# A change to a kernel

A Trainium2 kernel in raw Bass. Each change is traced through the code before it is run; then its result is given, and at the end why.

## The inputs

From the reference program:

~~~python
kernel_name = 'mk_vit_tower_d2_tok_img1024_r4_329e6b'
~~~

The reference program's inputs, by name, type and shape:

~~~text
x: float32 [32, 3, 96, 96]
L0_tok_ln1_g: float32 [768]
L0_tok_ln1_b: float32 [768]
L0_tok_W_proj: float32 [768, 256]
L0_tok_b_proj: float32 [256]
L0_tok_ln2_g: float32 [256]
L0_tok_ln2_b: float32 [256]
L0_tok_cls_token: float32 [1, 1, 256]
L0_tok_pos_emb: float32 [1, 37, 256]
L0_attn_W_Q: float32 [256, 256]
L0_attn_W_K: float32 [256, 256]
L0_attn_W_V: float32 [256, 256]
L0_attn_W_O: float32 [256, 256]
L0_attn_q_ln_w: float32 [16]
L0_attn_q_ln_b: float32 [16]
L0_attn_k_ln_w: float32 [16]
L0_attn_k_ln_b: float32 [16]
L0_attn_sparse_W_V: float32 [16, 16, 128]
L0_attn_sparse_W_O: float32 [16, 128, 16]
L0_ffn_gate_w: float32 [256, 8]
L0_ffn_w1: float32 [8, 256, 1024]
L0_ffn_b1: float32 [8, 1024]
L0_ffn_w2: float32 [8, 1024, 256]
L0_ffn_b2: float32 [8, 256]
L1_attn_W_DQ: float32 [256, 32]
L1_attn_b_DQ: float32 [32]
L1_attn_W_UQ: float32 [32, 1024]
L1_attn_b_UQ: float32 [1024]
L1_attn_W_DKV: float32 [256, 32]
L1_attn_b_DKV: float32 [32]
L1_attn_W_UK: float32 [32, 1024]
L1_attn_b_UK: float32 [1024]
L1_attn_W_UV: float32 [32, 1024]
L1_attn_b_UV: float32 [1024]
L1_attn_W_QR: float32 [32, 256]
L1_attn_b_QR: float32 [256]
L1_attn_W_KR: float32 [256, 32]
L1_attn_b_KR: float32 [32]
L1_attn_W_O: float32 [1024, 256]
L1_attn_b_O: float32 [256]
L1_ffn_router_w: float32 [16, 256]
L1_ffn_gate_up_proj: float32 [16, 256, 512]
L1_ffn_down_proj: float32 [16, 256, 256]
L1_ffn_shared_gate_w: float32 [1024, 256]
L1_ffn_shared_up_w: float32 [1024, 256]
L1_ffn_shared_down_w: float32 [256, 1024]
~~~

## The kernel

This version passes the check below. Parts that the changes do not touch are left out, as marked.

~~~python
import concourse.bass as bass
from concourse import mybir
from contextlib import ExitStack
F32 = mybir.dt.float32
BF16 = mybir.dt.bfloat16
I32 = mybir.dt.int32
U32 = mybir.dt.uint32
ALU = mybir.AluOpType
ACT = mybir.ActivationFunctionType
AX = mybir.AxisListType
P = 128
B, C, HW, PS = 32, 3, 96, 16
G = HW // PS
ED = 256
# ... lines 15 to 18 left out
S = NP + 1
TOK = B * S
NT = 10
QP = 64
PATCH_TILES = NT - 1
PAIRS = B // 2
# ... lines 25 to 29 left out
H1, DK, DC = 8, 128, 32
E1, FF1, SF = 16, 256, 1024
NU0, NU1 = (TOK + E0 * (UNIT0 - 1)) // UNIT0, (TOK + E1 * (UNIT1 - 1)) // UNIT1
NT0, NT1 = NU0 // UNITS0, NU1 // UNITS1
# ... lines 34 to 40 left out
        assert self.n in (0, self.per), (self.n, self.per)
        self.base, self.n = i * self.per + self.start, 0
    def did(self, ins):
        ins.then_inc(self.sem, 1)
        self.n += 1
    def wait(self):
        self.engine.wait_ge(self.sem, self.base + self.n)
def pipelined(engine, n, *stages):
    longest = max(delay for _, delay in stages)
    def step(at, r=None):
# ... lines 51 to 57 left out
    for at in range(2 * first):
# ... lines 59 to 62 left out
    for at in range(2 * (n // 2), n + longest):
# ... lines 64 to 66 left out
    for at in range(n + longest):
# ... lines 68 to 71 left out
def vit_tower(nc, a, out):
    ctx = ExitStack()
    with ctx:
# ... lines 75 to 86 left out
        xn = sb("xn", [P, NT, ED])
# ... lines 88 to 92 left out
        ones_col = sb("ones_col", [P, 1])
        ones_row = sb("ones_row", [1, P])
        before = sb("before", [P, P], BF16)
# ... lines 96 to 123 left out
        iota_p = sb("iota_p", [P, 1])
# ... lines 125 to 127 left out
        of_tile = sb("of_tile", [P, NT, NT0])
        token_of = sb("token_of", [P, NT, 2, NT0], BF16)
# ... lines 130 to 145 left out
        keyT = sb("keyT", [P, H1 // 2, P])
        valO = sb("valO", [P, 2, ED])
        bias_o = sb("bias_o", [P, ED])
        KB = 256
        R1, R2, R3, RE = 0, 64 * KB, 96 * KB, 156 * KB
        arena = sb("arena", [P, RE])
        arena_ap = arena[:, :]
        class Area:
            def __init__(self, start, end):
                self.next, self.end = start, end
            def take(self, *shape):
                n = 1
                for x in shape:
                    n *= x
                v = arena_ap[:, self.next:self.next + n]
                self.next += n
                assert self.next <= self.end, (self.next, self.end)
                if len(shape) == 1:
                    return v
                names = "abcd"[:len(shape)]
                return v.rearrange(f"p ({' '.join(names)}) -> p {' '.join(names)}",
                                   **{c: s for c, s in zip(names, shape)})
# ... lines 168 to 171 left out
        wx = Area(R2 - 8 * KB, R2)
        qT, kT, vT, woe = (wx.take(KC, ED) for _ in range(4))
        wx = Area(R1 + 52 * KB, R2 - 8 * KB)
        woT = wx.take(KC, ED)
        tiled_v, tiled_o, blockM = (wx.take(P) for _ in range(3))
        prep = Area(R2, R3)
        wq_raw, wk_raw, wv_raw, wo_raw = (prep.take(KC, ED) for _ in range(4))
        late = Area(R3 + 32 * KB, RE)
# ... lines 180 to 193 stand in the diff
        x_a = emb.take(C, PS, HW)
        sparse_v = emb.take(16, P)
# ... lines 196 to 200 left out
        emb1 = Area(R1, R2 - 8 * KB)
# ... lines 202 to 207 left out
        pos_rows, added_rows = xn[:, NT - 2, :], xn[:, NT - 1, :]
        at0 = Area(R3, R3 + 32 * KB)
# ... lines 210 to 214 left out
        at0 = Area(R3 + 32 * KB, RE)
# ... lines 216 to 225 left out
        moe = Area(R3 + 32 * KB, RE)
        experts0 = rings(moe, FF0, FF0 // P)
        at1 = Area(R3, R3 + 32 * KB)
        lat_u = at1.take(B, QP)
        lat_k = at1.take(B * S + QP - S)
        keys = at1.take(H1 // 2, B * S)
        at1 = Area(R2, R3)
        ctx1T = at1.take(2, NT * P)
        lat_v = at1.take(2, 2, 2 * DC)
# ... lines 235 to 238 left out
        sh = Area(RE - 24 * KB, RE)
# ... lines 240 to 242 left out
        sh = Area(R3, RE - 24 * KB)
        sT = sh.take(SF // P, 512)
        sg = sh.take(2, 512)
        scratch1 = sh.next
        experts1 = rings(sh, 2 * FF1, FF1 // P)
        spare_down = sh.take(2, FF1 // P * ED)
        columns = xn.rearrange("p t e -> p (t e)")
# ... lines 250 to 339 left out
        def arrived(engine, name, n=None):
            engine.wait_ge(load_sem[name], 16 * (len(loads[name]) if n is None else n))
        (prep_zeroed, consts_ready, averages_ready, prep_mm, prep_out, tiled_ready, ln1_stats, ln1_sd,
         ln1_turned, ln1_columns, laid, patch_mm, patchT_ready, z_mm, z_taken, ln2_stats, ln2_sd, rows_added, added_stored, embedded,
         ln_stats, ln_sd, nmr_ready, xn_ready, xT_mm, xT_ready,
         qk_mm, sq_ready, var_mm, log_ready, inverse_ready, late_stats, qk_norm, khead_ready, at0_zeroed,
         v_mm, v_ready, q_ready, k_ready, s_mm, s_taken, p_exp, h_loaded, t_mm, pT_ready, c_mm,
         c_norm, heads_mm, yT_ready, o_mm, o_taken,
# ... lines 348 to 351 left out
         prep_zeroed consts_ready averages_ready prep_mm prep_out tiled_ready ln1_stats ln1_sd
         ln1_turned ln1_columns laid patch_mm patchT_ready z_mm z_taken ln2_stats ln2_sd rows_added added_stored embedded
         ln_stats ln_sd nmr_ready xn_ready xT_mm xT_ready
         qk_mm sq_ready var_mm log_ready inverse_ready late_stats qk_norm khead_ready at0_zeroed
         v_mm v_ready q_ready k_ready s_mm s_taken p_exp h_loaded t_mm pT_ready c_mm
         c_norm heads_mm yT_ready o_mm o_taken
# ... lines 358 to 379 left out
        rows_stored, columns_ready, token_mm, token_at_ready = [sem(n) for n in """
         rows_stored columns_ready token_mm token_at_ready""".split()]
        below_ready = sem("below_ready")
        QK = [(which, (c,), n) for n in range(2) for which in range(2) for c in range(KC)] + [
            (which, (0, 1), 2) for which in range(2)]
        def qk_columns(v):
# ... lines 386 to 392 stand in the diff
        def prep_bank(n):
            if FIRST <= n < REST:
                return 2 + n % 2
            return 7 if n < 0 or n % 2 == 0 else 6 if n < FIRST else 4
# ... lines 397 to 411 left out
        LAID = [PATCHES.index((c, t, 2)) for t in (0, G) for c in range(C)] + [len(PATCHES)]
# ... lines 413 to 418 left out
                ("tile", 8), ("latents", 4), ("keys", 8), ("keys", 10)]
        def keys_before(pair):
            return 4 if 2 * pair + 1 < 13 else 8 if 2 * pair + 1 < 26 else 12
# ... lines 422 to 434 stand in the diff
                    engine.dma_start(dst, src).then_inc(load_sem[name], 16)
        block = ctx.enter_context(nc.Block())
        @block.sync
        def _(sp):
            load(sp, "proj", slice(0, 2))
            load(sp, "x_a0", slice(0, 2))
            load(sp, "sparse")
            load(sp, "x_a1", slice(0, 2))
            load(sp, "x_a2")
            load(sp, "x_b")
            sp.wait_ge(rows_added, 1)
            sp.dma_start(added, added_rows[0:S, :]).then_inc(added_stored, 16)
            load(sp, "attn0")
            sp.wait_ge(prep_zeroed, 1)
            sp.wait_ge(added_stored, 16)
            load(sp, "pos")
            load(sp, "small")
            zx = sorted_x1.rearrange("(n p) e -> p n e", p=P)
            for n in range(0, NT1, 8):
                m = min(8, NT1 - n)
                sp.dma_start(zx[:, n:n + m, :], zero.rearrange("p (o e) -> p o e", o=1).broadcast_to((P, m, ED)))\
                  .then_inc(zero_stored, 16)
            load(sp, "w2", slice(1, E0 // 2))
# ... lines 458 to 469 left out
            load(sp, "w1", slice(0, E0 // 2))
            sp.wait_ge(qk_norm, len(QK))
            load(sp, "w1", slice(E0 // 2, E0 - 2))
            sp.wait_ge(prep_out, prep_done(FIRST - 1))
            load(sp, "w1", slice(E0 - 2, E0 - 1))
            load(sp, "w2", slice(0, 1))
            def store_context(i):
                sp.wait_ge(c_norm, i + 1)
# ... lines 478 to 489 left out
            for i in range(PAIRS + 1):
                if i == PAIRS - 1:
                    sp.wait_ge(s_mm, PAIRS)
                    load(sp, "attn1a")
                if i < PAIRS:
                    store_context(i)
                if i:
# ... lines 497 to 503 stand in the diff
                def front(i, s, k):
                    sp.wait_ge(rows_mm[1], i)
                    sp.dma_start(rows_in[1][:, s:s + 1, :], xs[:, bass.ds(i, 1), :]).then_inc(rows_loaded[1][s], 16)
                sp.wait_ge(scattered, 16 * NT)
                pipelined(sp, NT1, (front, 0))
            def b2_rows(i, s, k):
                if i == 0:
                    sp.wait_ge(prep_mm, 1 + len(PREP))
                if i >= 2:
                    sp.wait_ge(y_stored[0][s], 16 * k)
                for q in range(UNITS0):
                    u = UNITS0 * i + q
                    e = sp.value_load(tile_e[0:1, 0, u:u + 1], min_val=0, max_val=E0 - 1)
                    sp.dma_start(rows_out[0][UNIT0 * q:UNIT0 * q + UNIT0, s, :],
                                 a["L0_ffn_b2"][bass.ds(e, 1), :].broadcast_to((UNIT0, ED))).then_inc(b2_loaded[s], 16)
# ... lines 519 to 521 left out
            load(sp, "shared_g")
            load(sp, "shared_up")
            for landed in gathered:
                sp.wait_ge(landed, 2 * 16)
            load(sp, "shared_d")
            load(sp, "gate_up", slice(0, GATE_UP_LATE[0]))
            sp.wait_ge(w_mm, 8)
            load(sp, "gate_up", slice(*GATE_UP_LATE))
            sp.wait_ge(w_mm, 12)
            load(sp, "gate_up", slice(GATE_UP_LATE[1], E1))
            sp.wait_ge(o1_mm, NT)
            load(sp, "down")
# ... lines 534 to 542 left out
        def _(pool):
            ch = Chain(pool, sem("pool_chain"))
# ... lines 545 to 547 left out
            def select(v, pattern, op, fill, base, mult):
                ch.did(pool.affine_select(out=v, in_=v, pattern=pattern, compare_op=op, fill=fill, base=base,
                                          channel_multiplier=mult))
# ... lines 551 to 569 left out
            pool.sem_inc(consts_ready, 1)
            ch.did(pool.iota(iota_j[:], pattern=[[1, P]], base=P * NT0, channel_multiplier=0,
                             allow_small_or_imprecise_dtypes=True))
            ch.did(pool.iota(iota_p[:], pattern=[[0, 1]], base=0, channel_multiplier=1,
                             allow_small_or_imprecise_dtypes=True))
            ch.did(pool.memset(ones_col[:], 1.0))
            pool.memset(ones_row[:], 1.0).then_inc(consts_ready, 1)
            pool.wait_ge(ln1_columns, 1)
            arrived(pool, "proj")
            for f in range(PC):
                weights = ln1_cols[:, f // 2, 2 + f % 2:3 + f % 2].broadcast_to((P, ED))
                ch.did(pool.tensor_tensor(out=b_part if f else b_sum, in0=w_proj[:, f, :], in1=weights, op=ALU.mult))
                ch.wait()
                if f:
                    ch.did(pool.tensor_tensor(out=b_sum, in0=b_sum, in1=b_part, op=ALU.add))
                    ch.wait()
            pool.sem_inc(consts_ready, 1)
            arrived(pool, "added")
            pool.tensor_tensor(out=added_rows[0:S, :], in0=added_rows[0:S, :], in1=pos_rows[0:S, :], op=ALU.add)\
                .then_inc(rows_added, 1)
            zeroed(keyT[:], down_u[:], down_k[:], bias_u[:], bias_k[:], zero, h[:, NT - 1, :])
            ch.wait()
            for v, at in ((bias_u, DC), (bias_u, 64 + DC), (bias_k, 2 * DC)):
# ... lines 593 to 595 left out
            pool.sem_inc(prep_zeroed, 1)
# ... lines 597 to 606 left out
            pool.sem_inc(at0_zeroed, 1)
            def queries(i):
                v = qn[:, :, 2 * i:2 * i + 2, :].rearrange("p c j n -> p c (j n)")
                pool.tensor_scalar(v, v, q_w[:, 0:1], q_b[:, 0:1], ALU.mult, ALU.add).then_inc(q_ready, 1)
            def keys_of(i):
                if i >= 2:
                    pool.wait_ge(s_mm, i - 1)
                for c in range(KC):
                    pool.tensor_tensor(
                        out=k_ring[i % 2][:, c],
                        in0=kn[:, c, 2 * i:2 * i + 2, :].rearrange("p j (o n) -> p j o n", o=1)
                        .broadcast_to((P, 2, 4, S)),
                        in1=k_of[:].rearrange("p (o h q) -> p o h q", o=1, q=1).broadcast_to((P, 2, 4, S)),
                        op=ALU.mult).then_inc(k_ready, 1)
            arrived(pool, "small")
# ... lines 622 to 625 left out
            for i in range(PAIRS):
                keys_of(i)
                if i + 2 < PAIRS:
                    queries(i + 2)
            def store_tokens():
                for t in range(NT):
                    n = P if t < NT - 1 else B
                    pool.wait_ge(xn_ready, NT + t + 1)
                    pool.dma_start(rows0[P * t:P * t + n, :], xn[0:n, t, :]).then_inc(rows_stored, 16)
            def tokens_by_place():
                pool.wait_ge(below_ready, 1)
                ch.did(pool.tensor_tensor(out=of_tile[:], in0=below[:, :, 1:NT0 + 1], in1=below[:, :, 0:NT0],
                                          op=ALU.subtract))
                ch.wait()
# ... lines 640 to 647 stand in the diff
                    pool.wait_ge(rows_stored, 16 * NT)
                    pool.wait_ge(prep_mm, 1 + PREP.index("uk1") + 1)
                pool.wait_ge(rows_mm[0], i)
                pool.indirect_dma_start(
                    out=rows_in[0][:, i % 2, :], out_offset=None, in_=rows0,
                    in_offset=bass.IndirectOffsetOnAxis(ap=token_at[:, i:i + 1].bitcast(U32), axis=0))\
                    .then_inc(rows_loaded[0][i % 2], 16)
# ... lines 655 to 657 left out
            def scatter1():
                pool.wait_ge(slots_ready, 2)
                pool.wait_ge(zero_stored, 16 * ZEROS)
                for t in range(NT):
                    n = P if t < NT - 1 else B
                    pool.indirect_dma_start(
                        out=sorted_x1, out_offset=bass.IndirectOffsetOnAxis(
                            ap=slot[0:n, 1, t:t + 1].bitcast(U32), axis=0),
                        in_=xn[0:n, t, :], in_offset=None).then_inc(scattered, 16)
# ... lines 667 to 672 left out
            def gather(l):
                for s in range(2):
                    pool.wait_ge(y_stored[l][s], 16 * ((nt_of[l] + 1 - s) // 2))
                for t in range(NT):
                    n = P if t < NT - 1 else B
                    pool.indirect_dma_start(
                        out=xn[0:n, t, :], out_offset=None, in_=sorted_y[l],
                        in_offset=bass.IndirectOffsetOnAxis(ap=slot[0:n, l, t:t + 1].bitcast(U32), axis=0))\
                        .then_inc(gathered[t // 2], 16)
            store_tokens()
            tokens_by_place()
# ... lines 684 to 689 stand in the diff
            def normalise1(i):
                pool.wait_ge(p1_sum, i + 1)
                pv = p1_ring[:, i % 3, :, 0:S]
                pool.tensor_tensor(out=pv, in0=pv, in1=sm1[:, i % 3, :].rearrange("p (g o) -> p g o", o=1)
                                   .broadcast_to((P, 8, S)), op=ALU.mult).then_inc(p1_norm, 1)
            def add_bias(t):
                pool.tensor_tensor(out=h[:, t, :], in0=h[:, t, :], in1=bias_o[:], op=ALU.add).then_inc(bias_added, 1)
            pool.wait_ge(prep_out, prep_done(len(PREP) - 1))
# ... lines 698 to 700 left out
            for i in range(PAIRS):
# ... lines 702 to 708 left out
        def _(act):
            def evacuated(done, dst, src):
                act.activation(dst, src, ACT.Copy).then_inc(done, 1)
            load(act, "ln1")
            load(act, "proj", slice(2, 4))
            load(act, "x_a0", slice(2, 4))
            load(act, "added")
            load(act, "x_a1", slice(2, 4))
# ... lines 717 to 724 left out
            def prep_out_of_psum(n):
                what = PREP[n]
                if what in ("v", "mix"):
                    return
                act.wait_ge(prep_mm, n + 2)
                src = bank(prep_bank(n))
                two = lambda v: v.rearrange("p k e -> p (k e)")
                if what in ("q", "k", "woT", "woe"):
                    dst = {"q": qT, "k": kT, "woT": woT, "woe": woe}[what]
                    evacuated(prep_out, two(dst), src)
                elif what == "router":
                    evacuated(prep_out, two(routerT1[:]), src[:, 0:KC * E1])
                elif what == "b1":
                    evacuated(prep_out, two(b1T[:]), src[:, 0:E0 * FF0 // P])
                elif what in ("uk0", "uk1"):
                    m = 4 * (what == "uk1")
                    evacuated(prep_out, two(ukT[:, m:m + 4, :]), src[:, 0:4 * (DC + 1)])
                elif what in ("uq", "uv"):
                    evacuated(prep_out, two(uqT if what == "uq" else uvT), src[:, 0:H1 * (DC + 1)])
                elif what == "keyT":
                    evacuated(prep_out, keyT[0:65].rearrange("p a (r n) -> p (a r) n", r=2)[:, :, 0:DC + 1],
                              src[0:65, 0:H1 * (DC + 1)].rearrange("p (g n) -> p g n", g=H1))
                elif what == "valO":
                    evacuated(prep_out, two(valO[:]), src)
                elif what == "bias_o":
                    evacuated(prep_out, bias_o[:], src[:, 0:ED])
# ... lines 751 to 791 left out
            def xT_out(n, t):
                act.wait_ge(xT_mm, NT * n + t + 1)
# ... lines 794 to 803 left out
            act.wait_ge(prep_mm, 1)
# ... lines 805 to 851 left out
            for v in range(len(QK)):
# ... lines 853 to 857 left out
                if v == len(QK) - 2:
                    prep_out_of_psum(PREP.index("b1"))
            prep_out_of_psum(PREP.index("woT"))
            scale_keys(len(QK) - 2)
            scale_keys(len(QK) - 1)
            prep_out_of_psum(PREP.index("woe"))
            act.wait_ge(at0_zeroed, 1)
            def values(i):
# ... lines 866 to 868 left out
                for half in range(2):
                    r = slice(64 * half, 64 * half + S)
# ... lines 871 to 889 left out
            for at in range(PAIRS + DRAIN):
                if 1 <= at <= PAIRS:
# ... lines 892 to 894 left out
                if at < PAIRS:
# ... lines 896 to 902 left out
                if at == PAIRS:
# ... lines 904 to 907 left out
                if at == PAIRS + DRAIN - 2:
                    for t in range(4, 7):
                        xT_out(1, t)
                for n in PREP_AT.get(at, ()):
                    prep_out_of_psum(n)
            deviation(1, 2)
            for t in range(7, NT):
# ... lines 915 to 921 stand in the diff
            expert = {}
            def experts_of_bias(i, s, k):
                expert[i] = [act.value_load(tile_e[0:1, 0, u:u + 1], min_val=0, max_val=E0 - 1)
                             for u in range(UNITS0 * i, UNITS0 * i + UNITS0)]
            def xfront(i, s, k):
                act.wait_ge(rows_mm[0], i + 2)
# ... lines 928 to 933 stand in the diff
                for c in range(FF0 // P):
                    for q, e in enumerate(expert[i]):
                        last = act.activation(hidT[0][:, s, c, UNIT0 * q:UNIT0 * q + UNIT0],
# ... lines 937 to 1002 left out
            def values1(i):
                act.wait_ge(lv_mm, i + 1)
                for half in range(2):
                    r = slice(64 * half, 64 * half + 64)
                    act.activation(lat_v[r, i % 2, :, DC * half:DC * half + DC],
                                   bank(6)[r, 0:2 * DC].rearrange("p (j d) -> p j d", j=2), ACT.Copy).then_inc(lv_ready, 1)
# ... lines 1009 to 1080 left out
        def _(dve):
# ... lines 1082 to 1086 left out
            dve.sem_inc(hid_ready[1], 1)
# ... lines 1088 to 1116 left out
            dve.wait_ge(consts_ready, 1)
# ... lines 1118 to 1128 left out
            dve.tensor_reduce(w_sum, wg_proj.rearrange("p f e -> p e f"), axis=AX.X, op=ALU.add).then_inc(averages_ready, 1)
            dve.wait_ge(ln1_turned, 2)
            dve.scalar_tensor_tensor(out=wg_proj, in0=over(bank(5)[:, 0:ED], PC), scalar=-1.0 / PD, in1=wg_proj,
                                     op0=ALU.mult, op1=ALU.add).then_inc(averages_ready, 1)
# ... lines 1133 to 1138 left out
            def take_z(t):
                dve.wait_ge(z_mm, t + 1)
                if t == 0:
                    dve.wait_ge(ln1_sd, 1)
                    dve.wait_ge(prep_out, 1)
                if t == G:
                    dve.wait_ge(ln1_sd, 2)
                dve.scalar_tensor_tensor(out=xn[:, t, :], in0=bank(2 + t % G)[:, 0:ED], scalar=rstd[:, t:t + 1],
                                         in1=bias_z, op0=ALU.mult, op1=ALU.add).then_inc(z_taken, 1)
# ... lines 1148 to 1162 left out
            def embed(b):
# ... lines 1164 to 1173 left out
                if t1 == NT:
                    dve.sem_inc(embedded, 1)
# ... lines 1176 to 1181 left out
            def normalise(n, t0, t1):
                for t in range(t0, t1):
                    dve.tensor_scalar(xn[:, t, :], h[:, t, :], meanvar[:, t, 0:1], rstd[:, t:t + 1],
                                      ALU.subtract, ALU.mult).then_inc(xn_ready, 1)
# ... lines 1186 to 1195 left out
            def negate0(b):
# ... lines 1197 to 1199 left out
                dve.scalar_tensor_tensor(out=nmr[:, t0:t1], in0=meanvar[:, t0:t1, 0], scalar=-1.0, in1=rstd[:, t0:t1],
                                         op0=ALU.mult, op1=ALU.mult).then_inc(nmr_ready, 1)
            def take(t):
                take_z(t)
                z_stats(t)
# ... lines 1205 to 1252 left out
            def value_weights():
                dve.wait_ge(prep_mm, 1 + PREP.index("v") + 1)
# ... lines 1255 to 1261 left out
            def mixing():
                dve.wait_ge(prep_mm, 1 + MIX + 1)
                dve.scalar_tensor_tensor(out=blockM, in0=bank(7 - MIX % 2)[:, 0:P], scalar=1.0 / (P * P),
                                         in1=blk, op0=ALU.mult, op1=ALU.mult).then_inc(mixed, 1)
# ... lines 1266 to 1280 left out
            def soften(i):
# ... lines 1282 to 1287 left out
                dve.tensor_tensor(out=p_ring[:, i % 2, :, 0:S].rearrange("p (s g) n -> p s g n", s=2), in0=sc,
                                  in1=mx[:, i % 2, :].rearrange("p (s g o) -> p s g o", s=2, o=1)
                                  .broadcast_to((P, 2, 8, S)), op=ALU.subtract).then_inc(s_taken, 1)
            def contexts_out(i):
# ... lines 1292 to 1297 left out
                dve.tensor_tensor(out=ctx_ring[:, i % 2, :].rearrange("p (g d) -> p g d", d=HD0),
                                  in0=both[:, :, 0:HD0], in1=wide(sm[:, i % 2, :], HD0), op=ALU.mult).then_inc(c_norm, 1)
# ... lines 1300 to 1323 left out
            def route_top(l):
# ... lines 1325 to 1331 left out
                if l:
                    dve.sem_inc(top_ready, 1)
# ... lines 1334 to 1347 left out
                dve.sem_inc(onehot_ready, 1)
# ... lines 1349 to 1374 left out
            def columns_of_tokens():
                dve.scalar_tensor_tensor(out=below[:], in0=over(iota_e[:, 0:NT0 + 1], NT), scalar=float(P),
                                         in1=wide(slot_f[:], NT0 + 1), op0=ALU.mult, op1=ALU.is_gt).then_inc(below_ready, 1)
# ... lines 1378 to 1383 left out
                dve.tensor_tensor(out=at_column, in0=over(iota_j[:], NT), in1=wide(column[:], P), op=ALU.is_equal)\
                   .then_inc(columns_ready, 1)
            def tokens_at():
                dve.wait_ge(token_mm, 1)
                ch.did(dve.tensor_reduce(token_f[:], bank(6)[:, 0:2 * NT0].rearrange("p (c i) -> p i c", c=2), axis=AX.X,
                                         op=ALU.add))
                ch.wait()
                dve.tensor_copy(token_at[:], token_f[:]).then_inc(token_at_ready, 1)
            def route_units(l):
                E, nu = e_of[l], nu_of[l]
                tl, bs, en = tiles_e[:, 0:E], base_e[:, 0:E], end_e[:, 0:E]
                ch.did(dve.tensor_tensor(out=en, in0=bs, in1=tl, op=ALU.add))
# ... lines 1396 to 1399 left out
                ch.did(dve.tensor_reduce(tile_e_f[0:1, 0:nu], tile_cmp[l], axis=AX.X, op=ALU.add))
# ... lines 1401 to 1404 left out
                dve.sem_inc(slots_ready, 1)
            route_top(0)
            dve.wait_ge(gate_ready, 1)
            ch.did(dve.tensor_reduce(weight[:], logits[:, :, 0:E0], axis=AX.X, op=ALU.add))
# ... lines 1409 to 1416 left out
            def add_gated(src, t):
                return dve.scalar_tensor_tensor(out=h[:, t, :], in0=src, scalar=weight[:, t:t + 1],
                                                in1=h[:, t, :], op0=ALU.mult, op1=ALU.add)
            expert = {}
            def spare_of(l):
# ... lines 1422 to 1425 left out
                def body(i, s, k):
                    if i == 0:
                        arrived(dve, ("w1", "gate_up")[l])
                        dve.wait_ge((rows_stored, scattered)[l], 16 * NT)
# ... lines 1430 to 1438 left out
            def spare_w2(i):
                if i == 0:
                    arrived(dve, "w2")
# ... lines 1442 to 1444 left out
                    dve.wait_ge(y_mm[0], i + 1)
                n = FF0 // P * ED
                dve.tensor_copy(spare_out[0][i == NT0 - 1][0], w2[:, bass.ds(expert[i] * n, n)])\
                   .then_inc(spare_out_ready[0], 1)
            def take_hid0(i, s, k):
                dve.wait_ge(hidT_mm[0], i)
                for half in range(2):
                    dve.wait_ge(hid_mm[0], i * 2 + half + 1)
                    dve.tensor_copy(hid[0][:, s, 512 * half:512 * half + 512], bank(2 + half)).then_inc(hid_ready[0], 1)
            def take_y0(i, s, k):
                dve.wait_ge(y_mm[0], i + 2)
                dve.wait_ge(b2_loaded[s], 16 * UNITS0 * (k + 1))
                dve.tensor_tensor(out=rows_out[0][:, s, :], in0=rows_out[0][:, s, :], in1=bank(6)[:, 0:ED], op=ALU.add)\
# ... lines 1458 to 1465 left out
            for at in range(NT0 + 2):
# ... lines 1467 to 1471 left out
                    spares0(at, at % 2, at // 2)
                if at == NT0:
# ... lines 1474 to 1479 stand in the diff
            dve.sem_inc(at1_zeroed, 1)
            def add_experts(t0, t1):
                for t in range(t0, t1):
                    dve.wait_ge(gathered[t // 2], 2 * 16)
                    ch.did(add_gated(xn[:, t, :], t))
# ... lines 1485 to 1504 left out
            def sums1(i):
                dve.wait_ge(p1_exp, i + 1)
                ch.did(dve.tensor_reduce(sm1[:, i % 3, :], p1_ring[:, i % 3, :, 0:S], axis=AX.X, op=ALU.add))
                ch.wait()
                dve.reciprocal(sm1[:, i % 3, :], sm1[:, i % 3, :]).then_inc(p1_sum, 1)
            def add_heads1(t):
# ... lines 1511 to 1513 left out
                dve.tensor_tensor(out=h[0:m, t, :], in0=h[0:m, t, :], in1=bank(5)[0:m, 0:ED], op=ALU.add)\
                   .then_inc(o_taken, 1)
            for at in range(PAIRS + HEADS1 + 1):
                if 1 <= at <= PAIRS:
                    sums1(at - 1)
                if at < PAIRS:
# ... lines 1520 to 1529 left out
            def shared_part(v):
# ... lines 1531 to 1534 left out
                dve.tensor_tensor(out=sT[:, f, 0:n], in0=bank(up_bank(v))[:, 0:n], in1=sg[:, v % 2, 0:n],
                                  op=ALU.mult).then_inc(sT_ready, 1)
# ... lines 1537 to 1541 left out
            def shared_out(bl):
                c0, n = BLOCKS[bl]
                for t in range(c0 // P, (c0 + n + P - 1) // P):
                    m = min(P, TOK - t * P)
                    dve.wait_ge(sho_mm, t + 1)
                    dve.tensor_tensor(out=h[0:m, t, :], in0=h[0:m, t, :], in1=bank(4 + t % 4)[0:m, 0:ED], op=ALU.add)\
                       .then_inc(sho_taken, 1)
            for v in range(SF // P):
# ... lines 1550 to 1554 left out
                if v == 3:
                    dve.wait_ge(gate_ready, 2)
                    dve.wait_ge(xT_mm, 4 * NT)
                    for t in range(NT):
                        ch.did(dve.tensor_scalar(xn[:, t, :], xn[:, t, :], weight[:, t:t + 1], None, ALU.mult))
# ... lines 1560 to 1566 left out
            def take_hid1(i, s, k):
                dve.wait_ge(hidT_mm[1], i)
                dve.wait_ge(silu1, i + 1)
                dve.tensor_tensor(out=hid[1][:, s, FF1:2 * FF1], in0=bank(2 + s)[:, FF1:2 * FF1], in1=hid[1][:, s, 0:FF1],
                                  op=ALU.mult).then_inc(hid_ready[1], 1)
# ... lines 1572 to 1574 left out
            for t in range(NT):
                m = P if t < NT - 1 else B
                dve.wait_ge(gathered[t // 2], 4 * 16)
                dve.tensor_tensor(out=h[0:m, t, :], in0=h[0:m, t, :], in1=xn[0:m, t, :], op=ALU.add)\
# ... lines 1579 to 1584 left out
        def _(pe):
            def product(dst, terms):
                for n, (l, r) in enumerate(terms):
                    last = pe.matmul(dst, l, r, start=n == 0, stop=n == len(terms) - 1)
                return last
            for ahead in (*rows_mm, *hidT_mm, *y_mm):
                pe.sem_inc(ahead, 1)
            pe.wait_ge(consts_ready, 2)
            def turned(dst, src, ident_n=P):
                return pe.transpose(dst, src, ident[0:ident_n, 0:ident_n])
            def prep_step(n):
                what = PREP[n]
                if n == 0:
                    arrived(pe, "attn0")
                    pe.wait_ge(prep_zeroed, 1)
                    pe.wait_ge(averages_ready, 1)
                    pe.wait_ge(prep_out, 1)
                elif what == "uk0":
                    arrived(pe, "attn1a")
# ... lines 1604 to 1609 stand in the diff
                    u = 5 if what == "v" else 4
                    pe.wait_ge(qk_norm, u + 1)
                if n >= 2:
                    if n - 2 == MIX:
                        pe.wait_ge(mixed, 2)
                    if n - 2 == PREP.index("v"):
                        pe.wait_ge(mixed, 1)
                    pe.wait_ge(prep_out, prep_done(n - 2))
# ... lines 1618 to 1634 left out
                elif what in ("uk0", "uk1"):
                    for m in range(4):
                        hd = m + 4 * (what == "uk1")
                        last = turned(b[:, (DC + 1) * m:(DC + 1) * (m + 1)], uk_raw[0:DC + 1, DK * hd:DK * hd + DK],
                                      DC + 1)
                elif what in ("uq", "uv"):
                    w = uq_raw if what == "uq" else uv_raw
                    for hd in range(H1):
                        last = turned(b[:, (DC + 1) * hd:(DC + 1) * (hd + 1)], w[0:DC + 1, DK * hd:DK * hd + DK],
                                      DC + 1)
                elif what == "keyT":
                    pe.wait_ge(prep_out, prep_done(n - 1))
                    for hd in range(H1):
                        o = (DC + 1) * hd
                        pe.matmul(b[0:DC, o:o + DC + 1], ukT[:, hd, 0:DC], uqT[:, hd, :], start=True, stop=True)
                        pe.matmul(b[DC:2 * DC, o:o + DC + 1], qr_raw[0:DC + 1, hd, :], ident[0:DC + 1, 0:DC + 1],
                                  start=True, stop=True)
                        last = pe.matmul(b[64:65, o:o + DC + 1], ukT[:, hd, DC:DC + 1], uqT[:, hd, :],
                                         start=True, stop=True)
                elif what == "valO":
                    pe.wait_ge(prep_out, prep_done(n - 1))
                    for hd in range(H1):
                        r, half = 32 * (hd // 2), hd % 2
# ... lines 1658 to 1665 stand in the diff
                elif what == "woe":
                    pe.wait_ge(mixed, 2)
                    for m in range(KC):
                        last = pe.matmul(b[:, ED * m:ED * m + ED], blockM, woT[:, m, :], start=True, stop=True)
                last.then_inc(prep_mm, 1)
            def patches_in(u):
# ... lines 1672 to 1674 left out
                if u in LAID:
                    pe.wait_ge(laid, LAID.index(u) + (LAID_0 if u else 1))
# ... lines 1677 to 1679 left out
                for q in range(2 * m):
                    dst = bank(u % 2)[:, P * q:P * q + P]
                    chunk = slice(P * (q % 2), P * (q % 2) + P)
# ... lines 1683 to 1693 left out
            def turn_normed(n, t):
# ... lines 1695 to 1697 left out
                for k in range(KC):
                    last = turned(bank((2 if n >= 2 else 0) + t % 2)[:, P * k:P * k + P], xn[:, t, P * k:P * k + P])
                last.then_inc(xT_mm, 1)
            arrived(pe, "ln1")
# ... lines 1702 to 1708 left out
            everywhere = ones_col[:, 0:1].broadcast_to((P, P))
# ... lines 1710 to 1712 left out
            product(bank(5)[:, 0:ED], [(everywhere, w_sum)]).then_inc(ln1_turned, 1)
            patches_in(2)
            pe.wait_ge(averages_ready, 3)
            for c in range(C):
                if c == C - 1:
                    pe.wait_ge(consts_ready, 3)
                    product(bank(7)[:, 0:ED], [(everywhere, b_sum), (ones_row[0:1, :], b_proj[0:1, :])])\
                        .then_inc(prep_mm, 1)
# ... lines 1721 to 1728 left out
            pe.wait_ge(prep_out, 1)
# ... lines 1730 to 1769 left out
            pe.wait_ge(prep_out, prep_done(EARLY - 1))
# ... lines 1771 to 1795 left out
            def scores0(i):
                pe.wait_ge(q_ready, min(i + 2, PAIRS))
# ... lines 1798 to 1816 left out
            def context0(i):
                pe.wait_ge(pT_ready, i + 1)
                pe.wait_ge(v_ready, 2 * i + 2)
                if i:
                    pe.wait_ge(c_norm, i)
# ... lines 1822 to 1852 left out
            pe.wait_ge(prep_out, prep_done(FIRST - 1))
            for at in range(PAIRS + DRAIN):
                if at == 0:
                    values0(0)
                if at < PAIRS:
                    scores0(at)
                if 1 <= at <= PAIRS:
# ... lines 1860 to 1862 left out
                if 1 <= at < PAIRS:
                    values0(at)
                if 1 <= at <= PAIRS:
# ... lines 1866 to 1869 left out
                if at == PAIRS:
                    pe.wait_ge(s_taken, PAIRS)
                    turn_and_route(0)
                if at == PAIRS + DRAIN - 2:
                    turn_and_route(1)
                for n in PREP_AT.get(at, ()):
                    prep_step(n)
            turn_and_route(2)
            pe.wait_ge(xT_ready, 2 * NT)
            def turn_shared_weights(v0, v1):
                for v in range(v0, v1):
                    arrived(pe, ("shared_g", "shared_up", "shared_d")[v // 4])
# ... lines 1882 to 1904 left out
            def tokens_by_place():
                pe.wait_ge(columns_ready, 3)
                for t in range(NT):
                    n = P if t < NT - 1 else B
                    last = pe.matmul(bank(6)[:, 0:2 * NT0], at_column[0:n, t, :],
                                     token_of[0:n, t].rearrange("p c i -> p (c i)"), start=t == 0, stop=t == NT - 1)
# ... lines 1911 to 1920 stand in the diff
            expert = [{}, {}]
            def expert_of(l):
                def body(i, s, k):
                    expert[l][i] = pe.value_load(tile_e[0:1, l, P // unit_of[l] * i:P // unit_of[l] * i + 1], min_val=0, max_val=e_of[l] - 1)
                return body
            def by_units(dst, lefts, weights, e, per, step, spares):
                unit = P // (1 + len(spares))
                for c, left in enumerate(lefts):
                    rights = [weights[:, bass.ds(e * per + step * c, dst.shape[1])]] + [
                        v[:, step * c:step * c + dst.shape[1]] for v in spares]
                    for q, right in enumerate(rights):
                        r = slice(unit * q, unit * q + unit)
# ... lines 1933 to 1963 left out
            for at in range(NT0 + 2):
# ... lines 1965 to 1971 left out
                    hidden0(at - 1, (at - 1) % 2, (at - 1) // 2)
                if at == NT0:
# ... lines 1974 to 1979 stand in the diff
                pe.wait_ge(xT_ready, 2 * NT + LATENT_TILES[bl][1])
                if v == 2:
                    pe.wait_ge(lat_ready, 2)
                product(bank(LATENT_BANK[v])[:, 0:n], [((down_u, down_k)[which][:, k, :], xT[:, k, c0:c0 + n])
                                                       for k in range(KC)]).then_inc(lat_mm, 1)
            def keys1(v):
# ... lines 1986 to 1989 left out
                pe.matmul(bank(KEY_BANK[v])[:, 0:n], keyT[:, v % 4, :], lat_k[:, c0:c0 + n], start=True, stop=True)\
# ... lines 1991 to 2016 left out
            def scores1(i):
# ... lines 2018 to 2020 left out
                for j in range(2):
                    for half in range(2):
                        r = slice(64 * half, 64 * half + 64)
# ... lines 2024 to 2027 left out
            def values1(i):
                if i:
                    pe.wait_ge(lv_ready, 2 * i)
                for j in range(2):
                    at = S * (2 * i + j)
                    for half in range(2):
                        last = pe.matmul(bank(6)[64 * half:64 * half + 64, DC * j:DC * j + DC], lat_k[0:DC, at:at + QP],
                                         ident[0:DC, 0:DC], start=True, stop=True)
# ... lines 2036 to 2163 left out
~~~

## The check

Each version is built for the chip and then run in the instruction-level simulator with its race detector on. The run must end, and the outputs must be finite and agree with the reference within bounds. A version can fail by a data race, a semaphore race, a deadlock, NaN or inf, wrong values, a read of memory that it has not written, or a refusal by the build. The simulator fills memory that was never written with NaN and refuses most reads of bytes that still belong to an earlier tile.

## Change 1, to the kernel above

~~~diff
--- before.py
+++ after.py
@@ -180,14 +180,15 @@
         uk_raw, uq_raw = (late.take(H1 * DK) for _ in range(2))
         qr_raw = late.take(H1, DC)
         uv_raw = late.take(H1 * DK)
-        wo1_raw = late.take(H1, ED)
+        assert late.next <= R3 + 54 * KB
+        late.next = R3 + 54 * KB
         uvT = late.take(H1, DC + 1)
-        b_o = late.take(ED)
         assert late.next <= R3 + 56 * KB
         late.next = R3 + 56 * KB
         ukT = late.take(H1, DC + 1)
         uqT = late.take(H1, DC + 1)
         scratch0 = late.next
+        wo1_raw, b_o, o_part = xn[:, 0:H1, :], xn[:, H1, :], xn[:, H1 + 1, :]
         squares = Area(R1 + 32 * KB, R2 - 8 * KB)
         sq = squares.take(10, 512)
         emb = Area(R3, RE)
@@ -386,7 +387,7 @@
             return len(QK[v][1]) * BLOCKS[QK[v][2]][1]
         SCALE0, SCALE1 = HD0 ** -0.5, (DK + DC) ** -0.5
         PREP = ["q", "k", "v", "b1", "woT", "mix", "woe", "uk0", "uk1", "uq", "router", "keyT", "uv", "valO", "bias_o"]
-        EARLY, FIRST, REST = PREP.index("v"), PREP.index("uk0"), PREP.index("uv")
+        EARLY, FIRST, REST = PREP.index("v"), PREP.index("uk0"), PREP.index("keyT")
         MIX = PREP.index("mix")
         def prep_done(n):
             return 1 + n + 1 - (n >= MIX) - (n >= PREP.index("v"))
@@ -422,13 +423,13 @@
         def turned_at(t1):
             return max(LAST_PAIR[t1 - 1] + HEADS1 + 2, len(FILL))
         LATENTS = [(which, bl) for bl in range(len(BLOCKS)) for which in range(2)]
+        CONSTS = 3
         e_of = [E0, E1]
         nt_of = [NT0, NT1]
         nu_of = [NU0, NU1]
         unit_of = [UNIT0, UNIT1]
         ZEROS = (NT1 + 7) // 8
-        PREP_AT = {PAIRS + 1: range(FIRST, FIRST + 2), PAIRS + 2: range(FIRST + 2, FIRST + 4),
-                   PAIRS + 3: range(FIRST + 4, REST)}
+        PREP_AT = {PAIRS + 1: range(FIRST, FIRST + 2), PAIRS + 2: range(FIRST + 2, REST)}
         def load(engine, name, part=slice(None)):
             with nc.allow_non_contiguous_dma(reason="columns of a few vectors"):
                 for dst, src in loads[name][part]:
@@ -497,7 +498,10 @@
                     load_heads(i - 1)
             load(sp, "w2", slice(E0 // 2, E0))
             sp.wait_ge(o_mm, NT)
-            load(sp, "attn1b")
+            load(sp, "attn1b", slice(0, 2))
+            sp.wait_ge(xT_mm, 2 * NT)
+            sp.wait_ge(rows_stored, 16 * NT)
+            load(sp, "attn1b", slice(2, 4))
             load(sp, "w1", slice(E0 - 1, E0))
             def experts1_rows():
                 xs = sorted_x1.rearrange("(t p) e -> p t e", p=P)
@@ -640,8 +644,20 @@
                 pool.tensor_tensor(out=token_of[:, :, 0, :], in0=of_tile[:],
                                    in1=thresholds[:, 0:UNITS0 * NT:UNITS0].rearrange("p (t o) -> p t o", o=1).broadcast_to((P, NT, NT0)),
                                    op=ALU.mult).then_inc(columns_ready, 1)
-                pool.tensor_scalar(token_of[:, :, 1, :], of_tile[:], iota_p[:, 0:1], None, ALU.mult)\
-                    .then_inc(columns_ready, 1)
+                pool.tensor_tensor(out=token_of[:, :, 1, :], in0=of_tile[:],
+                                   in1=iota_p[:].rearrange("p (t o) -> p t o", o=1).broadcast_to((P, NT, NT0)),
+                                   op=ALU.mult).then_inc(columns_ready, 1)
+            def sum_bias_of_values():
+                pool.wait_ge(prep_out, prep_done(PREP.index("uv")))
+                arrived(pool, "attn1b")
+                for hd in range(H1):
+                    ch.did(pool.tensor_tensor(out=o_part if hd else bias_o[:], in0=wo1_raw[:, hd, :],
+                                              in1=uvT[:, hd, DC:DC + 1].broadcast_to((P, ED)), op=ALU.mult))
+                    ch.wait()
+                    if hd:
+                        ch.did(pool.tensor_tensor(out=bias_o[:], in0=bias_o[:], in1=o_part, op=ALU.add))
+                        ch.wait()
+                pool.sem_inc(consts_ready, 1)
             def rows_of_tile(i):
                 if i == 0:
                     pool.wait_ge(token_at_ready, 1)
@@ -684,6 +700,8 @@
             for at in range(NT0 + 4):
                 if at < NT0:
                     rows_of_tile(at)
+                if at == 2:
+                    sum_bias_of_values()
                 if at >= 4:
                     store_rows0(at - 4)
             gather(0)
@@ -915,7 +933,7 @@
                 xT_out(1, t)
             act.wait_ge(top_ready, 1)
             act.activation(logits[:, :, 0:E0], logits[:, :, 0:E0], ACT.Exp).then_inc(gate_ready, 1)
-            for n in range(REST, len(PREP)):
+            for n in range(REST, len(PREP) - 1):
                 prep_out_of_psum(n)
             act.preload_act_table_set("gelu_and_others")
             act.wait_ge(slots_ready, 1)
@@ -928,6 +946,8 @@
                 act.activation(rowsT[0][:, s], bank(0)[:, 0:KC * P].rearrange("p (k n) -> p k n", k=KC), ACT.Copy)\
                    .then_inc(rowsT_ready[0], 1)
             def xback(i, s, k):
+                if i == 6:
+                    prep_out_of_psum(len(PREP) - 1)
                 act.wait_ge(hidT_mm[0], i + 2)
                 act.wait_ge(y_mm[0], i)
                 b1f = b1T[:, :, :].rearrange("p e c -> p (e c)")
@@ -1474,6 +1494,7 @@
                     spare_w2(NT0 - 1)
                 if at >= 2:
                     take_y0(at - 2, at % 2, (at - 2) // 2)
+            dve.wait_ge(prep_mm, 1 + len(PREP))
             for v in (lat_u, lat_k[:, B * S:], p1_ring, lat_v):
                 ch.did(dve.memset(v, 0.0))
             ch.wait()
@@ -1604,6 +1625,7 @@
                     pe.wait_ge(pT_ready, PAIRS)
                 elif what == "uv":
                     arrived(pe, "attn1b")
+                    pe.wait_ge(c_norm, PAIRS)
                 elif what == "b1":
                     arrived(pe, "small")
                 if what in ("v", "b1"):
@@ -1658,8 +1680,9 @@
                         last = pe.matmul(b[r:r + 32, ED * half:ED * half + ED], uvT[:, hd, 0:DC], wo1_raw[:, hd, :],
                                          start=True, stop=True)
                 elif what == "bias_o":
-                    last = product(b[:, 0:ED], [(uvT[:, hd, DC:DC + 1].broadcast_to((P, P)), wo1_raw[:, hd, :])
-                                                for hd in range(H1)] + [(ones_row[0:1, :], b_o[0:1, :])])
+                    pe.wait_ge(consts_ready, CONSTS + 1)
+                    last = product(b[:, 0:ED], [(ones_col[:, 0:1].broadcast_to((P, P)), bias_o[:]),
+                                                (ones_row[0:1, :], b_o[0:1, :])])
                 elif what == "mix":
                     pe.wait_ge(tiled_ready, 1)
                     last = pe.matmul(b[:, 0:P], tiled_o[0:H0, :], tiled_v[0:H0, :], start=True, stop=True)
@@ -1911,10 +1934,10 @@
                 last.then_inc(token_mm, 1)
             route(0)
             prep_step(REST)
+            tokens_by_place()
             prep_step(REST + 1)
-            tokens_by_place()
             prep_step(REST + 2)
-            pe.wait_ge(prep_out, prep_done(len(PREP) - 1))
+            pe.wait_ge(prep_out, prep_done(len(PREP) - 2))
             pe.wait_ge(slots_ready, 1)
             arrived(pe, "w1")
             arrived(pe, "w2")
@@ -1974,6 +1997,8 @@
                     turn_hidden0(NT0 - 1, (NT0 - 1) % 2, (NT0 - 1) // 2)
                 if at >= 2:
                     out0(at - 2, at % 2, (at - 2) // 2)
+                if at == 6:
+                    prep_step(len(PREP) - 1)
             def latent(v):
                 which, bl = LATENTS[v]
                 c0, n = IMAGE_BLOCKS[bl]
~~~

### Trace

1. The diff, hunk by hunk.
- Areas: `wo1_raw`, `b_o` and new `o_part` move into `xn` tiles 0..7, 8 and 9; `uvT` is pinned at R3+54 KB.
- `REST` goes from index 12 ("uv") to 11 ("keyT"), so keyT's PSUM bank changes.
- `CONSTS = 3` is added; `PREP_AT` loses its PAIRS+3 entry.
- SP: `attn1b` is split in two, with waits on `xT_mm` and `rows_stored` between.
- Pool: `token_of[..., 1, :]` is made by `tensor_tensor`; new `sum_bias_of_values` runs at loop position 2 and increments `consts_ready`.
- ACT: the last prep evacuation moves to `xback(6)`.
- DVE: a wait on `prep_mm` 1+15 precedes the memsets after the expert loop.
- PE: uv waits `c_norm`; bias_o becomes a ones-matrix product over `bias_o`; tokens move after keyT; bias_o moves to the end of `at == 6` in the expert loop; the pre-loop wait becomes `prep_done(len(PREP) - 2)`.

2. Space. `late` starts at R3+32 KB: `uk_raw` 32–36, `uq_raw` 36–40, `qr_raw` 40–41, `uv_raw` 41–45. The assert against 54 KB holds. `uvT` takes 8·33 = 264 floats, 54 to 55.03 KB, under 56. The `xn` views have shapes [P,8,256] and [P,256], as used.

3. Prep counts. PREP is q0 k1 v2 b1 3 woT4 mix5 woe6 uk0 7 uk1 8 uq9 router10 keyT11 uv12 valO13 bias_o14. `prep_done(13)` = 15-2 = 13 and `prep_done(14)` = 14. ACT evacuates 11, 12, 13 before the loop; PE waits for 13 before its loop. These agree.

4. Banks. keyT moves from bank 3 to `prep_bank(11)`: not in [7,11), odd, at least 7, hence bank 4. uv is 7, valO 4, bias_o 7. valO waits `prep_done(11)`, which frees bank 4. Whether `route(0)` leaves an unread result in bank 4, or the expert loop uses bank 7, stands in lines left out. Tokens use bank 6, which differs from both.

5. Does the new `xn` home lose its old contents too early? `store_tokens` reads `xn` by DMA and raises `rows_stored`; SP now waits `rows_stored` 16·NT and `xT_mm` 2·NT before the second part. The split presumes the last two entries of `attn1b` are the `xn` ones; that list is left out. Refilling by `gather(0)` waits `y_stored` for every tile. No failure shows here.

6. New Pool work. `sum_bias_of_values` multiplies SBUF operands only, with `ch.wait()` between dependent instructions. `consts_ready` receives 1 (after the constants), 1 (`ones_row`), 1 (after `b_sum`) in the printed lines, so the new increment makes 4 = CONSTS+1. `o_part` is written for hd ≥ 1 before the add reads it. The sum over partitions by ones gives the old product Σ_p uvT·wo1_raw, so the arithmetic matches.

7. Could Pool's sum fail to start? It needs `prep_out` for uv (ACT, before the loop) and `attn1b` (SP, before b2 rows). Pool reaches it after gathering tiles 0, 1, 2; the gather for tile 2 needs `rows_mm[0]` at 2, where 1 is pre-incremented, so tile 0's transposes suffice. It is reachable.

8. Who waits for the moved bias_o step? `prep_mm` gets 1 from `product(bank(7)...)` and 1 per `prep_step` through `last.then_inc(prep_mm, 1)`, 15 of them, 16 in all. The sixteenth now comes only at PE position 6, after `out0(4)`. The waiters for 16 are:
- ACT `xback(6)`, via `act.wait_ge(prep_mm, n + 2)` with n = 14;
- DVE after its loop, the added line;
- SP in `b2_rows`: `if i == 0: sp.wait_ge(prep_mm, 1 + len(PREP))`, which no hunk touches.

9. Run the SP case. Before the change, PE issued all 15 steps ahead of its expert loop, so SP passed. Now `prep_mm` stands at 1+14 = 15 when PE enters the loop. SP halts in `b2_rows(0)` before the `dma_start` into `rows_out[0]`, so `b2_loaded[0]` stays 0.

10. Does anybody in front of PE's position 6 need `b2_loaded`? DVE at = 2 calls `take_y0(0)`, with `dve.wait_ge(b2_loaded[s], 16 * UNITS0 * (k + 1))` = 16·UNITS0 for s = 0, k = 0. It never passes, and DVE stops in its in-order stream. DVE is also the engine that copies hidden rows: `take_hid0` writes `hid[0]` from banks 2 and 3 and raises `hid_ready[0]`. Whether `take_hid0` stands before or after `take_y0` within one position, tile 4's copy cannot be issued while DVE is stopped at position 2.

11. Can PE get to position 6 without it? Ahead of `prep_step(len(PREP) - 1)` PE runs `out0(4)`, which multiplies the transposed hidden rows of tile 4; those come from `hid[0]` by DVE. The bodies of `turn_hidden0` and `out0` are left out, but the passing code must order these reads after `hid_ready[0]`, the semaphore `take_hid0` raises for them. PE therefore halts no later than the turn for tile 4.

12. Is there another source of the sixteenth `prep_mm`, or of `b2_loaded`? The printed text has the ln1 product and `prep_step` only, and the ACT formula n + 2 confirms one count per step. Extra counts would break it. The b2 DMA is the only printed increment of `b2_loaded`. The cycle is closed: SP waits PE's bias_o; PE waits DVE's hidden copies; DVE waits SP's b2 rows.

13. Remaining places. The DVE wait after the loop passes once PE can finish, and ACT `xback(6)` comes after PE's position 6 work in the pipeline only if the loop moves. Neither breaks the cycle. keyT still precedes `token_mm`, so the row gathers follow its reads of `qr_raw`.

14. Weighing. The bank 4 and bank 7 questions are open but hidden. The three-engine cycle through `prep_mm` 16 holds on every schedule and is met at expert tile 0 to 4 of layer 0, before any output exists. The forecast is a deadlock.

Verdict before the run: it deadlocks (chance of passing: 4 in 100).

### Result

The version failed with a data race.

~~~text
RaceCondition: Single-core race (core 0)
WRITE(xn) without proper synchronization with prior op READ(xn) which is Pool instruction #118, but this WRITE is only synchronized with Pool instructions through #114.
Prior Instruction I-943 :  PL TensorTensor wait:S[ld_attn1b]>=64 out=[dt.float32@bias_o_set:[[256, 128], [1, 256]]] in=[dt.float32@xn_set:[[2560, 128], [1, 256]], dt.float32@arena_set+38432:[[39936, 128], [0, 256]]] op=AluOpType.mult  update:S[pool_chain]++1
Current Instruction I-5141 : DVE TensorCopy out=[dt.float32@xn_set:[[2560, 128], [1, 2048]]] in=[dt.float32@arena_set:R[DVE_tmp_5146][[39936, 128], [1, 2048]]]  update:S[spare_out_ready0]++1
~~~

## Trying a fix

The read is Pool #118: `sum_bias_of_values` at hd 0 reads `wo1_raw` in `xn` columns 0..255. The write, I-5141, is `spare_w2`'s copy of 2048 columns into `xn` from column 0, likely tile 0's. DVE knows Pool only through #114; #115 to #117 fit the gathers of tiles 0, 1 and 2. Moving `wo1_raw` into `xn` set this off, as `rows_stored` and `arrived(dve, "w2")` cover neither Pool's reads nor valO's on PE. The first copy must follow both. `consts_ready` 4 marks the sum and its loads; `prep_mm` 15 marks valO. Waiting in `spare_w2` spares every other engine a wait. Separately, `b2_rows` still asks for 16, the cycle of trace steps 8 to 12. `rows_out[0]` covers no bias_o operand, so valO's count of 15 is enough.

~~~diff
--- before.py
+++ after.py
@@ -513,5 +513,5 @@
             def b2_rows(i, s, k):
                 if i == 0:
-                    sp.wait_ge(prep_mm, 1 + len(PREP))
+                    sp.wait_ge(prep_mm, len(PREP))
                 if i >= 2:
                     sp.wait_ge(y_stored[0][s], 16 * k)
@@ -1460,4 +1460,6 @@
                 if i == 0:
                     arrived(dve, "w2")
+                    dve.wait_ge(consts_ready, CONSTS + 1)
+                    dve.wait_ge(prep_mm, len(PREP))
                 if i == NT0 - 1:
                     dve.wait_ge(hid_mm[0], 2 * NT0)
~~~

The first spare copy now follows every read of `wo1_raw`. Pool's sum needs uv's evacuation, the loads and `rows_mm[0]` at 2, which PE likely gives at position 0 without a spare, so the new wait should close no cycle. SP passes at 15, before PE's expert loop, and `b2_loaded` can rise. `b_o` lies at columns 2048 to 2303, outside the copy. Banks 4 and 7 and the hidden areas remain the risk; passing is likelier than not. Chance of passing: 77 in 100.

The patched version passed the check.

The run confirms that both waits together build and pass; neither was tested alone, nor was the patched version run on a chip. The `consts_ready` wait cures the race. The `prep_mm` wait beside it adds no order, because Pool reaches the sum after `rows_mm[0]` reaches 2, behind valO. The claim about `rows_out[0]` rests on the left-out `rings`.

## Why change 1 failed

The deciding rule comes from the message: a write must be ordered after every earlier read of its bytes. Before the change `wo1_raw` had a place in the arena, and Pool did not read it, so the first spare copy into `xn` had only the token rows' readers to respect.

The second fault has its own rule: a wait for a count must not stand ahead of work that the producer needs before it can give that count.

A chip could be harmed too. The Trainium skill's page "Trainium Architecture — The Big Picture" calls unsynced concurrent access to the same memory a real hazard, and a Pool read that came after the copy would put w2 values into `bias_o`. That was not run.

The trace in hindsight. Step 5 went wrong. It asked only whether the old `xn` contents were still needed, named `gather(0)` as the refill, and ended "No failure shows here". It assumed that nothing else writes `xn` during the expert loop.

The printed code gave a hint otherwise. The body in `spare_of` makes DVE wait for `(rows_stored, scattered)[l]`, two semaphores raised by DMAs that read `xn`. A DVE step that waits for the first in layer 0 and the second in layer 1 is probably followed by an overwrite of `xn`. Step 6 checked the sum's operands and chain but not who overwrites `wo1_raw`.

The cycle of steps 8 to 12 recounts correctly, though step 11 rests on the left-out bodies of `turn_hidden0` and `out0`. It was not run to a hang, because the race stopped the simulator first. The patched version lowers SP's wait to 15 and so lacks it. Step 14 named that deadlock as the outcome and left the race out.

To carry over. When operands move into a buffer whose old contents are finished, list every later writer of those bytes under any alias. Check that each is ordered after every new reader; a wait on a DMA that reads the buffer may point to such a writer.
